# A change to a kernel

A Trainium2 kernel in Tile. Each change is traced through the code before it is run; then its result is given, and at the end why.

## The kernel

This version passes the check below. Parts that the changes do not touch are left out, as marked.

~~~python
import math
from contextlib import ExitStack
import concourse.bass as bass
import concourse.tile as tile
from concourse import mybir
from concourse.bass import ds
from concourse.masks import make_identity
from concourse._compat import with_exitstack
F32 = mybir.dt.float32
BF16 = mybir.dt.bfloat16
I32 = mybir.dt.int32
AF = mybir.ActivationFunctionType
ALU = mybir.AluOpType
AX = mybir.AxisListType
P = 128
CH = 16
ROUND = 16
RING = 64
BINS = 64
NBLK = 512
GT = 4
GL = 2
FAR = float(1 << 21)
NEG = -1e30
HUGE = 3e38
MINIT = -1e25
# ... lines 27 to 32 stand in the diff
RANK = dict(table=0, empty=0, gather=1, attend=1, prepare=2, mask=3, typed=3, late=4, query=1)
PLAN_US = None
GATHER_US = 1.31
HOP_US = 0.12
class When:
    def __init__(self):
        self.us = None
class Lock:
    def __init__(self):
        self.free, self.queue = 0.0, []
    def take(self):
        w = When()
        if self.free is None:
            self.queue.append(w)
        else:
            w.us, self.free = self.free, None
        return w
    def give(self, us):
        if self.queue:
            self.queue.pop(0).us = us
        else:
            self.free = us
class Work:
    def __init__(self, cols, rows=1.0):
        self.cols, self.rows = 4 * cols, rows
class Clock:
    SPAN, RISE, HOLD = 3.413, 0.78, 0.42
    def __init__(self):
        self.window, self.busy, self.full = 0, 0.0, False
    def run(self, us, work):
        window, busy, full = self.window, self.busy, self.full
        left = work.cols * work.rows
        while True:
            w = int(us / self.SPAN)
            if w != window:
                full = w == window + 1 and busy >= (self.HOLD if full else self.RISE) * self.SPAN
                window, busy = w, 0.0
            rate = 2400.0 if full else 1200.0
            took = min(left / rate, (w + 1) * self.SPAN - us + 1e-6)
            us, busy, left = us + took, busy + took, left - took * rate
            if left <= 1e-3:
                break
        late = 0.2 + (1.0 - work.rows) * work.cols / rate
        return us, us + late, (window, busy, full)
class Plan:
    def __init__(self, us=0.0):
        self.free = {e: us for e in ("PE", "DVE", "ACT", "POOL", "SP", "DMA")}
        self.threads, self.born = [], 0
        self.clock = Clock()
    def spawn(self, steps, rank, us=0.0):
        self.born += 1
        t = [rank, self.born, us, steps, None]
        self.threads.append(t)
        self.step(t, None)
# ... lines 87 to 91 left out
    def start(self, t):
        engines, took, needs = t[4]
        us = t[2]
        for x in needs:
            at = x.us if isinstance(x, When) else x
# ... lines 97 to 105 left out
    def run(self):
        while self.threads:
            best = None
            for t in self.threads:
                at = self.start(t)
                if at is not None:
                    key = (at[1], -1 if at[2] == "POOL" and t[0] != RANK["gather"] else t[0], t[1])
                    if best is None or key < best[0]:
                        best = (key, t, at)
            assert best is not None, "the plan is stuck"
            _, t, (end, us, e) = best
            if e == "PE":
                self.free[e], end, state = self.clock.run(us, t[4][1])
                self.clock.window, self.clock.busy, self.clock.full = state
            else:
                self.free[e] = end
            end += HOP_US
            self.step(t, (end, e) if isinstance(t[4][0], tuple) else end)
def dve_us(n):
    return 0.15 + n / 960
def act_us(n):
    return 0.14 + n / 1200
def slot_profile(n, e, tiles):
    lam = e / n
    p, below, tail = math.exp(-lam), 0.0, []
    for s in range(int(4 * lam) + 64):
        below += p
        tail.append(n * (1.0 - below))
        p *= lam / (s + 1)
    out = []
    for t in range(tiles):
        allowed = max(0.02, t * P - 2.0 * math.sqrt(t * P))
        out.append(max(4, next(s for s, x in enumerate(tail) if x <= allowed)))
    return out
@with_exitstack
def gnn_kernel(ctx: ExitStack, tc: tile.TileContext, x, src, dst, etype, ntype, Wk, Wq, Wv, Wa,
               Watt, Wmsg, pri, skip, ln_g, ln_b, ff_w, ff_b, out):
    nc = tc.nc
    N, D = x.shape
    E = src.shape[0]
    L, NT = Wk.shape[:2]
    H, RT, HS = Watt.shape[1:4]
    NTILE = -(-N // P)
    NP = NTILE * P
    KB = NBLK // P
    BL = -(-E // NBLK)
    EC = KB * BL
    EP = P * EC
    ELAST = E - (P - 1) * EC
    assert D == P and H * HS == P and 0 < ELAST <= EC and NTILE < BINS and GT * P == 512
# ... lines 156 to 161 stand in the diff
    SLOTS = sum(profile)
    assert max(profile) + 1 <= RING
    NODST = BINS * P - 1
    dram = ctx.enter_context(tc.tile_pool(name="dram", bufs=1, space=bass.MemoryType.DRAM))
    const = ctx.enter_context(tc.tile_pool(name="const", bufs=1))
    def dtile(name, shape, dt=F32):
        return dram.tile(shape, dt, tag=name, name=name)
    tables = [dtile(f"table{i}", [ROWS, ROW]) for i in range(L)]
    qrows = [dtile(f"qrows{i}", [NP, P]) for i in range(L)]
    posd = dtile("posd", [NP], I32)
    hid = dtile("hid", [NP, P])
    xperm = dtile("xperm", [NP, P])
    tyrow = dtile("tyrow", [NP])
    states = [dtile(f"state{i}", [NP, 2 * H + P]) for i in range(L)]
    recs = dtile("recs", [NP, 4], I32)
    over = dtile("over", [NP, 2], I32)
    dsort = dtile("dsort", [NBLK, BL], I32)
    csort = dtile("csort", [NBLK + 1, BL], I32)
    def ctile(name, shape, dt=F32):
        return const.tile(shape, dt, tag=name, name=name)
    ident = ctile("ident", [P, P])
    make_identity(nc, ident)
    eps = ctile("eps", [P, 1])
    nc.vector.memset(eps, EPS)
    init = ctile("init", [P, 2 * H + P])
    nc.vector.memset(init, 0.0)
    nc.vector.memset(init[:, 0:H], MINIT)
# ... lines 189 to 192 left out
    idx_all = ctile("idx_all", [P, SLOTS], I32)
    pen_all = ctile("pen_all", [P, SLOTS], BF16)
# ... lines 195 to 199 left out
    first = early.enter_context(tc.tile_pool(name="first", bufs=1))
    def load_typed(pool, name, w):
        t = pool.tile([P, NT, P], F32, tag=name, name=name)
        nc.sync.dma_start(out=t, in_=w.rearrange("t d o -> d t o"))
        return t
# ... lines 205 to 211 left out
    def load_project(pool, layer):
        wk, wv = load_typed(pool, "wk", Wk[layer]), load_typed(pool, "wv", Wv[layer])
        wq = load_typed(pool, "wq", Wq[layer])
        bk, bv = load_blocks(pool, "bk", Watt[layer]), load_blocks(pool, "bv", Wmsg[layer])
        pr = pool.tile([P, RT], F32, tag="pr", name="pr")
        for h in range(H):
            nc.sync.dma_start(out=pr[h * HS : (h + 1) * HS], in_=pri[layer, h][None, :].to_broadcast([HS, RT]))
        nc.vector.tensor_scalar(pr, pr, float(HS) ** -0.5, None, op0=ALU.mult)
        nc.vector.tensor_tensor(bk, bk, pr[:, :, None].to_broadcast(list(bk.shape)), op=ALU.mult)
        return wk, wv, wq, bk, bv
# ... lines 222 to 225 left out
    pp = prep.enter_context(tc.tile_pool(name="prep", bufs=1, side="right"))
# ... lines 227 to 236 left out
    before = pp.tile([P, 1], I32, tag="before")
# ... lines 238 to 241 left out
    nc.vector.scalar_tensor_tensor(comb, src_i, float(RT), typ_i, op0=ALU.mult, op1=ALU.add)
# ... lines 243 to 259 left out
    with tc.tile_pool(name="prep_ps", bufs=1, space=bass.MemoryType.PSUM) as pps:
# ... lines 261 to 263 left out
        nc.vector.tensor_reduce(bad, tmp, axis=AX.X, op=ALU.add)
# ... lines 265 to 275 left out
    def run(steps):
        try:
            at = steps.send(None)
            while True:
                at = steps.send((0.0, at[0][0]) if isinstance(at[0], tuple) else 0.0)
        except StopIteration as end:
            return end.value
    def load_group(pool, tag, ap, t0, n, bufs):
        t = pool.tile([P, n, P], F32, tag=f"{tag}{n}", name=tag, bufs=bufs)
        nc.sync.dma_start(out=t, in_=ap[t0 * P : (t0 + n) * P].rearrange("(j p) d -> p j d", p=P))
        return t
# ... lines 287 to 289 left out
        us = yield "PE", Work(n * P), needs
# ... lines 291 to 293 left out
    def typed(pool, tag, xT, types, M, cols, rows, opens, ends, clear, needs):
        ready, busy = [When() for _ in range(NT)], [When() for _ in range(NT)]
        masks, last = {}, [0.0]
        def mask():
            for t in range(NT):
                us = yield "DVE", dve_us(M), [*needs, busy[t - XM] if t >= XM else 0.0]
                xm = pool.tile([P, M], F32, tag=f"{tag}{M}", name=tag, bufs=XM)
                nc.vector.scalar_tensor_tensor(xm, types[:, :M], float(t), xT[:, :M], op0=ALU.is_equal, op1=ALU.mult)
                masks[t], ready[t].us, last[0] = xm, us, us
        plan.spawn(mask(), RANK["mask"])
        for t in range(NT):
            busy[t].us = yield "PE", Work(M * (len(cols) + len(rows))), [ready[t], clear]
            xm = masks.pop(t)
            if t == 0:
                for a in opens:
                    nc.tensor.matmul(a, zeros[:, :P], zeros[:, : a.shape[-1]], start=True, stop=False)
            todo = [(w, acc[:, :M], None) for w, acc in cols]
            todo += [(w, acc[:, c : c + P], slice(c, c + P)) for w, acc in rows for c in range(0, M, P)]
            for i, (w, to, c) in enumerate(todo):
                last_of = t == NT - 1 and i in ends
                if c is None:
                    nc.tensor.matmul(to, w[:, t], xm, start=False, stop=last_of)
                else:
                    nc.tensor.matmul(to, xm[:, c], w[:, t], start=False, stop=last_of)
        return busy[-1].us, last[0]
    def copied(pool, tag, acc, M, bufs, needs):
        us, e = yield ("ACT", "DVE"), (act_us(M), dve_us(M)), needs
        t = pool.tile([P, M], F32, tag=f"{tag}{M}", name=tag, bufs=bufs)
        if e == "ACT":
            nc.scalar.copy(t, acc[:, :M])
        else:
            nc.vector.tensor_copy(t, acc[:, :M])
        return t, us
    emptied = []
    def table_rows(banks, st, kT, vT, j, bk, bv, needs, free):
        nodes = slice(j * P, (j + 1) * P)
        width = 2 * HS
        per = TAB // width
        halves = [[], []]
        for t0 in range(0, RT, per):
            i = 2 * t0 // RT
            filled = halves[i]
            for kv, (cT, blk) in enumerate(((kT, bk), (vT, bv))):
                for g in range(P // width):
                    rows = slice(g * width, (g + 1) * width)
                    us = yield "PE", Work(TAB, width / P), [*needs, *emptied[-len(banks):][:1]]
                    tab = banks[len(emptied) % len(banks)]
                    nc.tensor.matmul(tab, cT[rows, nodes], blk[rows, t0 : t0 + per].rearrange("p t o -> p (t o)"),
                                     start=True, stop=True)
                    c0 = kv * P + g * width
                    done = When()
                    emptied.append(done)
                    filled.append(done)
                    def empty(to=st[:, t0 : t0 + per, c0 : c0 + width], tab=tab, done=done, us=us, i=i):
                        done.us, e = yield ("ACT", "DVE"), (act_us(TAB), dve_us(TAB)), [us, free[i]]
                        (nc.scalar.copy if e == "ACT" else nc.vector.tensor_copy)(
                            to, tab.rearrange("p (t o) -> p t o", o=width))
                    plan.spawn(empty(), RANK["empty"])
        return halves
    xperm_rows = lambda g: xperm[g[0] * P : (g[-1] + 1) * P].rearrange("(j p) d -> p j d", p=P)
    pp = keep.enter_context(tc.tile_pool(name="prep2", bufs=1, side="right"))
    qall = kp.tile([P, NTILE, P], F32, tag="qall", name="qall")
    ap = early.enter_context(tc.tile_pool(name="ap", bufs=2))
    ps = early.enter_context(tc.tile_pool(name="ps", bufs=1, space=bass.MemoryType.PSUM))
# ... lines 358 to 363 left out
    def prepare():
# ... lines 365 to 375 left out
        for t0 in range(0, NC1, CB):
# ... lines 377 to 381 left out
            for k in range(KB):
# ... lines 383 to 385 left out
                got = yield "PE", Work(n * 60), [us]
# ... lines 387 to 389 left out
        us = yield "DVE", 1.0, [got]
# ... lines 391 to 397 left out
        for t0 in range(0, NC1, CB):
# ... lines 399 to 401 left out
            for t in range(n):
                nc.gpsimd.indirect_dma_start(
                    out=part[:, t], out_offset=None, in_=dsort,
                    in_offset=bass.IndirectOffsetOnAxis(ap=blk_i[:, t0 + t : t0 + t + 1], axis=0),
                    bounds_check=NBLK - 1, oob_is_err=False)
# ... lines 407 to 413 left out
            if t0:
                yield "DVE", 0.0, [landed]
                yield from wait
            landed, wait = us + 2.5, count()
        yield "DVE", 0.0, [landed]
        yield from wait
        yield "DVE", 0.3, ()
        nc.vector.scalar_tensor_tensor(begin, blk, float(BL), begin, op0=ALU.mult, op1=ALU.add)
# ... lines 422 to 431 left out
        us = yield "DVE", 0.6, ()
# ... lines 433 to 436 left out
        us = yield "DVE", 0.2, ()
        bin_ = pp.tile([P, NTILE], F32, tag="bin_")
        nc.vector.tensor_scalar(bin_, deg, float(BINS - 1), -1.0, op0=ALU.min, op1=ALU.mult)
        got = yield "POOL", 2.0, ()
# ... lines 441 to 452 left out
        us = yield "DVE", 0.3, ()
# ... lines 454 to 458 left out
        for lhs, to in ((ones_b, total), (upper, ahead)):
            for c0 in range(0, BT, 448):
                us = yield "PE", Work(112), [us]
                n_ps = prep_bank()
                nc.tensor.matmul(n_ps[:, :448], lhs, hot_f[:, c0 : c0 + 448], start=True, stop=True)
                us = yield "ACT", act_us(448), [us]
                nc.scalar.copy(to[:, c0 : c0 + 448], n_ps[:, :448])
        yield "DVE", 2 * dve_us(BT), [us]
        upto = sp.tile([P, BT], F32, tag="upto")
        nc.vector.tensor_tensor_scan(upto, total, total, 0.0, op0=ALU.add, op1=ALU.max)
        yield "DVE", dve_us(BT), ()
        nc.vector.tensor_sub(upto, upto, total)
        yield "DVE", dve_us(BT), ()
        nc.vector.tensor_tensor(upto, upto, ahead, op=ALU.add)
        yield "DVE", dve_us(BT), ()
        nc.vector.tensor_tensor(upto, upto, hot_f, op=ALU.mult)
        yield "DVE", dve_us(BT), ()
        pos_f = pp.tile([P, NTILE], F32, tag="pos_f")
        nc.vector.tensor_reduce(pos_f, upto.rearrange("p (b t) -> p t b", b=BINS), axis=AX.X, op=ALU.add)
        us = yield "DVE", 1.0, ()
        pos = pp.tile([P, NTILE], I32, tag="pos")
        nc.vector.tensor_copy(pos, pos_f)
        nc.vector.tensor_copy(mine[:, :, 0], begin[:, :NTILE])
        nc.vector.tensor_copy(mine[:, :, 1], deg)
        nc.vector.tensor_copy(mine[:, :, 2], nid[:, :NTILE])
        nc.vector.tensor_copy(mine[:, :, 3], nt_i)
# ... lines 485 to 491 stand in the diff
            apart(s, "recs")
        got = yield "SP", 0.4, [got + 2.5]
        nc.sync.dma_start(out=posn, in_=posd.rearrange("(t p) -> p t", p=P))
        placed.us = got + 20.0
        us = yield "SP", 0.4, [us + 2.5]
        nc.sync.dma_start(out=rec, in_=recs.rearrange("(t p) c -> p t c", p=P))
        stage.close()
        sq = stage.enter_context(tc.tile_pool(name="slots", bufs=1, side="right"))
        us = yield "DVE", 0.3, [us + 8.0]
        deg_p = sq.tile([P, NTILE], F32, tag="deg_p")
        nc.vector.tensor_copy(deg_p, rec[:, :, 1])
        ty = sq.tile([P, NTILE], F32, tag="ty")
        nc.vector.tensor_copy(ty, rec[:, :, 3])
        yield "DVE", 1.7, ()
        nc.vector.memset(idx_all, 0)
        got = yield "POOL", 0.5, [us]
        slot = sq.tile([P, RING], F32, tag="slot")
        nc.gpsimd.iota(slot, pattern=[[1, RING]], base=0, channel_multiplier=0, allow_small_or_imprecise_dtypes=True)
        for g in WIDE:
            n = len(g)
            xg = sq.tile([P, GT, P], F32, tag="xg", name="xg", bufs=2)
            if g[-1] == NTILE - 1:
# ... lines 514 to 520 stand in the diff
                    bounds_check=N - 1, oob_is_err=False)
            yield "SP", 0.4, [us + 2.5]
            nc.sync.dma_start(out=xperm_rows(g), in_=xg[:, :n])
        empty = sq.tile([P, SLOTS], F32, tag="empty")
        for t in range(NTILE):
            span = slice(offset[t], offset[t] + profile[t])
            us = yield "POOL", GATHER_US, ()
            nc.gpsimd.indirect_dma_start(
                out=idx_all[:, span], out_offset=None, in_=csort,
                in_offset=bass.IndirectOffsetOnAxis(ap=rec[:, t, 0:1], axis=1),
                bounds_check=EP - 1, oob_is_err=False)
            yield "DVE", 0.2, [got]
            nc.vector.tensor_scalar(empty[:, span], slot[:, : profile[t]], deg_p[:, t : t + 1], None, op0=ALU.is_ge)
        yield "DVE", dve_us(SLOTS), ()
        nc.vector.tensor_scalar(pen_all, empty, -HUGE, HUGE, op0=ALU.mult, op1=ALU.add)
        yield "DVE", dve_us(SLOTS), ()
        nc.vector.scalar_tensor_tensor(pen_all, empty, NEG, pen_all, op0=ALU.mult, op1=ALU.add)
        many = sq.tile([P, NTILE], F32, tag="many")
        for t in range(NTILE):
            if t % 8 == 0:
                yield "DVE", 0.5, ()
            nc.vector.memset(many[:, t : t + 1], float(profile[t]))
        us = yield "DVE", 0.8, ()
        nc.vector.tensor_tensor(ov[:, :, 0], rec[:, :, 0], many, op=ALU.add)
# ... lines 545 to 547 left out
        us = yield "PE", Work(P), [us]
# ... lines 549 to 575 left out
        us = yield "DVE", dve_us(NTILE * NT), ()
# ... lines 577 to 600 left out
    wk, wv, wq, bk, bv = w0
    st = first.tile([P, RT, ROW], F32, tag="st", name="st")
# ... lines 603 to 605 left out
    HALF = GL * P
    def bank(pool, name):
        return pool.tile([P, GT * P], F32, tag=name, name=name)
    tabs, kv, xb, aq = [bank(ps, f"tab{i}") for i in range(4)], bank(ps, "kv"), bank(ps, "xb"), bank(ps, "aq")
    def load_nodes(n0, n):
        t = ap.tile([P, GL, P], F32, tag="rows", name="rows", bufs=3)
# ... lines 612 to 616 left out
        if full < n:
            left = N - n0 - full * P
            nc.sync.dma_start(out=t[:left, full], in_=x[n0 + full * P : N])
        return t
    def first_typed():
        read = []
        for i, g in enumerate(GROUPS):
            n0, n = g[0] * P, len(g)
            M = n * P
            got = yield "SP", 0.9, read[-3:][:1] if i > 2 else ()
            rows = load_nodes(n0, n)
# ... lines 628 to 635 left out
    def one_typed(i, rows, ti, got):
        g = GROUPS[i]
        n = len(g)
        M = n * P
        us = yield "DVE", dve_us(M), [got] + ([masked_at[i - 2]] if i > 1 else [])
        tf = ap.tile([P, HALF], F32, tag="types", name="types")
        nc.vector.tensor_copy(tf[:, :M], ti[:, :M])
        xT, us = yield from transposed(xb, rows, n, [got] + ([masked_at[i - 1]] if i else []))
        end, masked_at[i].us = yield from typed(
            ap, "xm", xT, tf, M, [(wk, kv[:, :HALF]), (wv, kv[:, HALF:])], [(wq, aq)],
            [kv, aq[:, :M]], (1, n + 1), queried[i - 1] if i else 0.0, [us])
        if i > 1:
            yield "SP", 0.0, [used[i - 2]]
        kT, ks = yield from copied(ap, "kT", kv[:, :HALF], M, 2, [end])
        vT, vs = yield from copied(ap, "vT", kv[:, HALF:], M, 2, [end])
        columns[i] = kT, vT
        made[i].us = max(ks, vs)
        us, e = yield ("ACT", "DVE"), (act_us(M), dve_us(M)), [end]
# ... lines 654 to 657 left out
    def first_tables():
        free = [0.0, 0.0]
        for i, g in enumerate(GROUPS):
            yield "SP", 0.0, [made[i]]
            kT, vT = columns[i]
            for j, t in enumerate(g):
                dest = tables[0][t * P * RT : (t + 1) * P * RT].rearrange("(p t) c -> p t c", t=RT)
                halves = yield from table_rows(tabs, st, kT, vT, j, bk, bv, [made[i]], free)
                free = [When(), When()]
                for c in range(2):
                    plan.spawn(send(dest, c, halves[c], free[c]), 0)
            used[i].us = plan.free["PE"]
    def send(dest, c, filled, done):
        us = yield "SP", 0.8, filled
        for s0 in (c * RT // 2, c * RT // 2 + RT // 4):
            nc.sync.dma_start(out=dest[:, s0 : s0 + RT // 4], in_=st[:, s0 : s0 + RT // 4])
        done.us = (yield "DMA", 5.4, [us]) + 2.0
    def first_queries():
        for i, g in enumerate(GROUPS):
            for t in g:
                yield "POOL", GATHER_US, [placed, queried[i]]
                s = nc.gpsimd.indirect_dma_start(
                    out=qrows[0], out_offset=bass.IndirectOffsetOnAxis(ap=posn[:, t : t + 1], axis=0),
                    in_=qall[:, t], in_offset=None, bounds_check=NP - 1, oob_is_err=False)
                apart(s, "qrows")
    plan = Plan()
    with tc.manual_schedule():
        plan.spawn(first_typed(), RANK["typed"])
        plan.spawn(first_tables(), RANK["table"])
        plan.spawn(prepare(), RANK["prepare"])
        plan.spawn(first_queries(), RANK["late"])
        plan.run()
# ... lines 690 to 718 stand in the diff
        got += 2.5
        s0, sc = 0, None
        for r in pieces:
            m = r.stop - r.start
            kk = ring[:, r, :P]
            us = yield "DVE", dve_us(m * P), [*landed[s0 : s0 + m], *needs]
            if sc is None:
                sc = sb[:, : (n + 1) * H].rearrange("p (s h) -> p s h", h=H)
            nc.vector.tensor_tensor(kk, kk, q[:, None, :].to_broadcast([P, m, P]), op=ALU.mult)
            yield "DVE", dve_us(m * P), ()
            nc.vector.tensor_reduce(sc[:, s0 : s0 + m], kk.rearrange("p s (h d) -> p s h d", h=H), axis=AX.X, op=ALU.add)
            s0 += m
        read.us = us
        yield "DVE", 3 * dve_us(n * H) + 0.2, [got]
        nc.vector.tensor_tensor(sc[:, :n], sc[:, :n], pen[:, :n, None].to_broadcast([P, n, H]), op=ALU.min)
        nc.vector.tensor_copy(sc[:, n], state[:, :H])
        top = bp.tile([P, H], F32, tag="top", name="top")
        nc.vector.tensor_reduce(top, sc.rearrange("p s h -> p h s"), axis=AX.X, op=ALU.max)
        us = yield "DVE", dve_us(n * H), ()
# ... lines 738 to 779 stand in the diff
            nc.sync.dma_start(out=over.rearrange("(t p) c -> p t c", p=P), in_=low)
            with tc.For_i(0, NP, P) as n0:
                lo = bp.tile([P, 2], I32, tag="lo", name="lo")
                nc.sync.dma_start(out=lo, in_=over[ds(n0, P)])
                wi = bp.tile([P, ROUND], I32, tag="wi", name="wi")
                nc.vector.memset(wi, 0)
                nc.gpsimd.indirect_dma_start(
                    out=wi, out_offset=None, in_=csort,
                    in_offset=bass.IndirectOffsetOnAxis(ap=lo[:, 0:1], axis=1), bounds_check=EP - 1, oob_is_err=False)
                lo_f = bp.tile([P, 1], F32, tag="lo_f", name="lo_f")
                nc.vector.tensor_copy(lo_f, lo[:, 1:2])
                no = bp.tile([P, ROUND], F32, tag="no", name="no")
                nc.gpsimd.iota(no, pattern=[[1, ROUND]], base=0, channel_multiplier=0,
                               allow_small_or_imprecise_dtypes=True)
                nc.vector.tensor_scalar(no, no, lo_f, None, op0=ALU.is_ge)
                limit = bp.tile([P, ROUND], F32, tag="limit", name="limit")
                nc.vector.tensor_scalar(limit, no, -HUGE, HUGE, op0=ALU.mult, op1=ALU.add)
                nc.vector.scalar_tensor_tensor(no, no, NEG, limit, op0=ALU.mult, op1=ALU.add)
# ... lines 798 to 862 stand in the diff
        yield "SP", 0.4, needs
# ... lines 864 to 917 stand in the diff
            s = nc.gpsimd.indirect_dma_start(
                out=out, out_offset=bass.IndirectOffsetOnAxis(ap=rec[:, t, 2:3], axis=0), in_=o[:, j], in_offset=None,
# ... lines 920 to 948 stand in the diff
        def free(m, us):
            for s in range(freed_to[0], freed_to[0] + m):
                freed[s].us = us
# ... lines 952 to 982 stand in the diff
                us = yield "DVE", 0.4 + dve_us(P), ()
                nc.vector.tensor_scalar(den, den, 1e-30, None, op0=ALU.max)
# ... lines 985 to 1003 stand in the diff
            tc.tile_pool(name="cnt_ps", bufs=1, space=bass.MemoryType.PSUM) as cps:
        def tl(name, cols, dt=F32):
            return cp.tile([P, cols], dt, tag=name, name=name)
        lanes = tl("lanes", P)
        nc.gpsimd.iota(lanes, pattern=[[1, P]], base=0, channel_multiplier=0,
                       allow_small_or_imprecise_dtypes=True)
        part = tl("part", 1)
        nc.gpsimd.iota(part, pattern=[[1, 1]], base=0, channel_multiplier=1,
# ... lines 1012 to 1021 left out
        def split(c):
            d_i = tl("d_i", 1, I32)
            nc.vector.tensor_copy(d_i, dst_i[:, ds(c, 1)])
            d_f = tl("d_f", 1)
            nc.vector.tensor_copy(d_f, d_i)
            lo_i = tl("lo_i", 1, I32)
            nc.vector.tensor_scalar(lo_i, d_i, P - 1, None, op0=ALU.bitwise_and)
            hi_i = tl("hi_i", 1, I32)
# ... lines 1030 to 1064 left out
        sums = tl("sums", NTILE)
# ... lines 1066 to 1071 left out
        nc.vector.tensor_tensor_scan(starts, none, sums, 0.0, op0=ALU.add, op1=ALU.add)
# ... lines 1073 to 1076 left out
        with tc.For_i(0, EC, 1) as c:
            d_f, oh_lo, oh_hi = split(c)
            to = tl("to", 1)
# ... lines 1080 to 1095 left out
def kernel(**inputs):
# ... lines 1097 to 1103 left out
    for name in _INS:
        a = _np.ascontiguousarray(inputs[name])
        arrays[f"in_{name}_dram"] = a
        args.append(nc.dram_tensor(f"in_{name}_dram", a.shape, _mybir.dt.from_np(a.dtype), kind="ExternalInput").ap())
    args.append(nc.dram_tensor("out_0_dram", inputs["x"].shape, F32, kind="ExternalOutput").ap())
# ... lines 1109 to 1112 left out
~~~

## The check

Each version is built for the chip and then run in the instruction-level simulator with its race detector on. The run must end, and the outputs must be finite and agree with the reference within bounds. A version can fail by a data race, a semaphore race, a deadlock, NaN or inf, wrong values, a read of memory that it has not written, or a refusal by the build. The simulator fills memory that was never written with NaN and refuses most reads of bytes that still belong to an earlier tile. Tile gives a tile its slot at its first write; tiles of one tag take their slots in the order in which the code first writes them, while other ready work may be reordered; a deadlock over slots is found when the kernel is built.

## Change 1, to the kernel above

~~~diff
--- before.py
+++ after.py
@@ -27,6 +27,10 @@
 EPS = 1e-5
 XM = 4
 MARGIN = 8.0
+RECS_US = 3.3
+XG_US = 2.4
+RINGS = (64, 96)
+XML = (4, 16)
 LATE = 40.0
 TAB = 512
 GS = 4
@@ -156,6 +160,11 @@
     ROWS = NP * RT
     ROW = 2 * P
     GROUPS = [list(range(a, min(a + GL, NTILE))) for a in range(0, NTILE, GL)]
+    LAST, a = [], 0
+    for n in [GT] * ((NTILE - 9) // GT) + [GT - 1] * ((NTILE - 9) % GT // 3) + [3, 2, 2, 1, 1]:
+        LAST.append(list(range(a, a + n)))
+        a += n
+    assert a == NTILE
     WIDE = [list(range(a, min(a + GT, NTILE))) for a in range(0, NTILE, GT)]
     profile = slot_profile(N, E, NTILE)
     offset = [sum(profile[:t]) for t in range(NTILE)]
@@ -485,7 +494,7 @@
         got = yield "SP", 0.4, [us]
         nc.sync.dma_start(out=posd.rearrange("(p t) -> p t", t=NTILE), in_=pos)
         for t in range(NTILE):
-            us = yield "POOL", GATHER_US, [us]
+            us = yield "POOL", RECS_US, [us]
             s = nc.gpsimd.indirect_dma_start(
                 out=recs, out_offset=bass.IndirectOffsetOnAxis(ap=pos[:, t : t + 1], axis=0),
                 in_=mine[:, t], in_offset=None, bounds_check=NP - 1, oob_is_err=False)
@@ -514,7 +523,7 @@
                 yield "DVE", 0.5, ()
                 nc.vector.memset(xg, 0.0)
             for j, t in enumerate(g):
-                us = yield "POOL", GATHER_US, ()
+                us = yield "POOL", XG_US, ()
                 nc.gpsimd.indirect_dma_start(
                     out=xg[:, j], out_offset=None, in_=x,
                     in_offset=bass.IndirectOffsetOnAxis(ap=rec[:, t, 2:3], axis=0),
@@ -690,29 +699,26 @@
     keep.close()
     early.close()
     ps = ctx.enter_context(tc.tile_pool(name="psl", bufs=1, space=bass.MemoryType.PSUM))
-    tabs, kv, xb, aq = [bank(ps, f"tab{i}") for i in range(3)], bank(ps, "kv"), bank(ps, "xb"), bank(ps, "aq")
-    sums, sb = bank(ps, "sums"), bank(ps, "sb")
+    tabs, ak, av, aq = [bank(ps, f"tab{i}") for i in range(3)], bank(ps, "ak"), bank(ps, "av"), bank(ps, "aq")
+    xb, sb = bank(ps, "xb"), bank(ps, "sb")
     QC = GT * P - P
-    wp = ctx.enter_context(tc.tile_pool(name="wp", bufs=1))
-    st = wp.tile([P, RT, ROW], F32, tag="st", name="st")
     g_bc = [rows_bc(f"g{i}", ln_g[i]) for i in range(L)]
     b_bc = [rows_bc(f"b{i}", ln_b[i]) for i in range(L)]
     fb_bc = rows_bc("fb", ff_b)
     fw = ctile("fw", [P, P])
     nc.sync.dma_start(out=fw, in_=ff_w)
-    rp = ctx.enter_context(tc.tile_pool(name="ring", bufs=1, side="right"))
-    ring = rp.tile([P, RING, ROW], F32, tag="ring", name="ring")
-    low = rp.tile([P, NTILE, 2], I32, tag="low", name="low")
+    low = ctile("low", [P, NTILE, 2], I32)
     bp = ctx.enter_context(tc.tile_pool(name="bp", bufs=2))
-    fp = ctx.enter_context(tc.tile_pool(name="fp", bufs=1))
-    def gather(layer, idx, s, place):
+    NG = len(LAST)
+    group_of = {t: i for i, g in enumerate(LAST) for t in g}
+    def gather(layer, ring, idx, s, place):
         nc.gpsimd.indirect_dma_start(
             out=ring[:, place], out_offset=None, in_=tables[layer],
             in_offset=bass.IndirectOffsetOnAxis(ap=idx[:, s : s + 1], axis=0),
             bounds_check=ROWS - 1, oob_is_err=False)
     def heads(t):
         return t.rearrange("p (h d) -> p h d", h=H)
-    def attend(pieces, pen, n, q, before, acc, landed, free, needs, read):
+    def attend(ring, pieces, pen, n, q, before, acc, landed, free, needs, read):
         got = yield "SP", 0.4, ()
         state = bp.tile([P, 2 * H + P], F32, tag="state", name="state")
         nc.sync.dma_start(out=state, in_=before)
@@ -738,42 +744,30 @@
         nc.vector.tensor_tensor(sc, sc, top[:, None, :].to_broadcast([P, n + 1, H]), op=ALU.subtract)
         exped = yield "ACT", act_us(n * H) + 1.28, [us]
         nc.scalar.activation(sc, sc, AF.Exp)
-        s0 = held = 0
-        left, fresh = [], True
+        yield "DVE", dve_us(n * H) + 0.7, [exped]
         den = bp.tile([P, H], F32, tag="den", name="den")
-        for r in pieces:
-            m = r.stop - r.start
-            vv = ring[:, r, P:]
-            us = yield "DVE", dve_us(m * P), [exped]
-            nc.vector.tensor_tensor(
-                vv.rearrange("p s (h d) -> p s h d", h=H), vv.rearrange("p s (h d) -> p s h d", h=H),
-                sc[:, s0 : s0 + m, :, None].to_broadcast([P, m, H, HS]), op=ALU.mult)
-            left += [slice(c, min(c + GS, r.stop)) for c in range(r.start, r.stop, GS)]
-            if m >= GS or not fresh:
-                left.sort(key=lambda c: c.start - c.stop)
-                summed = yield "PE", Work(sum(c.stop - c.start for c in left) * P), [us]
-                for c in left:
-                    nc.tensor.matmul(sums[:, : (c.stop - c.start) * P], ident, ring[:, c, P:],
-                                     start=fresh, stop=(c is left[-1] and s0 + m == n))
-                    fresh = False
-                left = []
-            s0 += m
-            held += m
-            if not left:
-                free(held, summed)
-                held = 0
-        yield "DVE", dve_us(n * H) + 0.7, [exped]
         nc.vector.tensor_reduce(den, sc[:, :n].rearrange("p s h -> p h s"), axis=AX.X, op=ALU.add)
         nc.vector.tensor_tensor(state[:, H : 2 * H], state[:, H : 2 * H], sc[:, n], op=ALU.mult)
         nc.vector.tensor_tensor(den, den, state[:, H : 2 * H], op=ALU.add)
         nc.vector.tensor_tensor(heads(acc), heads(state[:, 2 * H :]),
                                 sc[:, n, :, None].to_broadcast([P, H, HS]), op=ALU.mult)
-        us = yield "DVE", dve_us(GS * P) + 0.25, [summed]
         add = bp.tile([P, P], F32, tag="add", name="add")
-        nc.vector.tensor_reduce(add, sums.rearrange("p (j c) -> p c j", j=GS), axis=AX.X, op=ALU.add)
-        nc.vector.tensor_tensor(acc, acc, add, op=ALU.add)
+        s0 = 0
+        for r in pieces:
+            m = r.stop - r.start
+            vv = ring[:, r, P:]
+            yield "DVE", dve_us(m * P), ()
+            nc.vector.tensor_tensor(
+                vv.rearrange("p s (h d) -> p s h d", h=H), vv.rearrange("p s (h d) -> p s h d", h=H),
+                sc[:, s0 : s0 + m, :, None].to_broadcast([P, m, H, HS]), op=ALU.mult)
+            us = yield "DVE", 0.1 + m * P * 0.00172, ()
+            nc.vector.tensor_reduce(add, vv.rearrange("p s c -> p c s"), axis=AX.X, op=ALU.add)
+            free(m, us)
+            yield "DVE", dve_us(P), ()
+            nc.vector.tensor_tensor(acc, acc, add, op=ALU.add)
+            s0 += m
         return top, den
-    def attend_over(layer):
+    def attend_over(layer, ring):
         rounds = nc.values_load(n_over[0:1, 0:1], min_val=0, max_val=E // ROUND + 1)
         nc.vector.tensor_copy(low, ov)
         with tc.For_i(0, rounds, 1):
@@ -798,65 +792,96 @@
                 q = bp.tile([P, P], F32, tag="qs", name="qs", bufs=1)
                 nc.sync.dma_start(out=q, in_=qrows[layer][ds(n0, P)])
                 for i in range(ROUND):
-                    gather(layer, wi, i, i)
+                    gather(layer, ring, wi, i, i)
                 after = bp.tile([P, 2 * H + P], F32, tag="after", name="after", bufs=1)
-                top, den = run(attend([slice(0, ROUND)], no, ROUND, q, states[layer][ds(n0, P)],
+                top, den = run(attend(ring, [slice(0, ROUND)], no, ROUND, q, states[layer][ds(n0, P)],
                                       after[:, 2 * H :], [0.0] * ROUND, lambda m, us: None, (), When()))
                 nc.vector.tensor_copy(after[:, :H], top)
                 nc.vector.tensor_copy(after[:, H : 2 * H], den)
                 nc.sync.dma_start(out=states[layer][ds(n0, P)], in_=after)
             nc.vector.tensor_scalar(low[:, :, 0], low[:, :, 0], float(ROUND), None, op0=ALU.add)
             nc.vector.tensor_scalar(low[:, :, 1], low[:, :, 1], float(-ROUND), None, op0=ALU.add)
-    def norm(h, n):
+    def typed_cols(fp, xm_bufs, xT, types, M, maps, needs):
+        ready, busy = [When() for _ in range(NT)], [When() for _ in range(NT)]
+        masks = {}
+        def mask():
+            for t in range(NT):
+                us = yield "DVE", dve_us(M), [*needs, busy[t - xm_bufs] if t >= xm_bufs else 0.0]
+                xm = fp.tile([P, GT * P], F32, tag="xm", name="xm", bufs=xm_bufs)
+                nc.vector.scalar_tensor_tensor(xm[:, :M], types[:, :M], float(t), xT[:, :M], op0=ALU.is_equal, op1=ALU.mult)
+                masks[t], ready[t].us = xm, us
+        plan.spawn(mask(), RANK["mask"])
+        for t in range(NT):
+            busy[t].us = yield "PE", Work(M * len(maps)), [ready[t]]
+            xm = masks.pop(t)
+            for w, to in maps:
+                nc.tensor.matmul(to[:, :M], w[:, t], xm[:, :M], start=(t == 0), stop=(t == NT - 1))
+        return busy[-1].us
+    def copied4(fp, tag, acc, M, needs):
+        us, e = yield ("ACT", "DVE"), (act_us(M), dve_us(M)), needs
+        t = fp.tile([P, GT * P], F32, tag=tag, name=tag)
+        if e == "ACT":
+            nc.scalar.copy(t[:, :M], acc[:, :M])
+        else:
+            nc.vector.tensor_copy(t[:, :M], acc[:, :M])
+        return t, us
+    def turned(t, cT, n, needs):
+        us = yield "PE", Work(n * P), needs
+        for j in range(n):
+            nc.tensor.transpose(t[:, j * P : (j + 1) * P], cT[:, j * P : (j + 1) * P], ident)
+        return us
+    def norm(fp, h, n):
         us = yield "DVE", n * 0.55, ()
-        mv = fp.tile([P, GL, 2], F32, tag="mv", name="mv", bufs=2)
+        mv = fp.tile([P, GT, 2], F32, tag="mv", name="mv")
         for j in range(n):
             bst = fp.tile([P, 6], F32, tag="bst", name="bst", bufs=2)
             nc.vector.bn_stats(bst, h[:, j])
             nc.vector.bn_aggr(mv[:, j], bst)
         us = yield "ACT", 1.6, [us]
-        rs = fp.tile([P, GL], F32, tag="rs", name="rs", bufs=2)
+        rs = fp.tile([P, GT], F32, tag="rs", name="rs")
         nc.scalar.activation(rs[:, :n], mv[:, :n, 1], AF.Sqrt, bias=eps)
         us = yield "DVE", 0.2 + n * dve_us(P), [us]
         nc.vector.reciprocal(rs[:, :n], rs[:, :n])
         for j in range(n):
             nc.vector.tensor_scalar(h[:, j], h[:, j], mv[:, j, 0:1], rs[:, j : j + 1], op0=ALU.subtract, op1=ALU.mult)
         return us
-    NG = len(GROUPS)
-    def behind(layer, i, hag, fetched, needs, weights, wa, at):
-        g = GROUPS[i]
+    def load4(fp, tag, ap, t0, n, bufs):
+        t = fp.tile([P, GT, P], F32, tag=tag, name=tag, bufs=bufs)
+        nc.sync.dma_start(out=t[:, :n], in_=ap[t0 * P : (t0 + n) * P].rearrange("(j p) d -> p j d", p=P))
+        return t
+    def behind(fp, layer, i, hag, fetched, needs, weights, wa, at):
+        g = LAST[i]
         t0, n = g[0], len(g)
         M = n * P
         turn = locks["m"].take()
         xs, types, got = fetched
         xT, us = yield from transposed(xb, hag, n, [*needs, turn])
         at["hag"][i].us = us
-        y = aq[:, :HALF]
-        us, _ = yield from typed(fp, "xm", xT, types, M, [], [(wa, y)], [y[:, :M]], (n - 1,), 0.0, [us, got])
-        y3 = y.rearrange("p (j m) -> p j m", j=GL)[:, :n]
-        us = yield "ACT", act_us(M) + 1.28, [us] + ([at["h"][i - 2]] if i > 1 else [])
-        h = fp.tile([P, n, P], F32, tag=f"h{n}", name="h", bufs=2)
+        us = yield from typed_cols(fp, XML[layer], xT, types, M, [(wa, aq)], [us, got])
+        yT, us = yield from copied4(fp, "yT", aq, M, [us])
+        us = yield from turned(xb, yT, n, [us])
+        y3 = xb.rearrange("p (j m) -> p j m", j=GT)[:, :n]
+        us = yield "ACT", act_us(M) + 1.28, [us] + ([at["h"][i - 1]] if i else [])
+        h = fp.tile([P, GT, P], F32, tag="h", name="h")[:, :n]
         nc.scalar.activation(h, y3, AF.Tanh, scale=0.5)
         us = yield "DVE", dve_us(M), [us]
         nc.vector.scalar_tensor_tensor(h, h, 1.0, y3, op0=ALU.add, op1=ALU.mult)
-        locks["m"].give(us)
         for j, t in enumerate(g):
             xs_us = yield "ACT", 0.3, [got]
             nc.scalar.activation(xs[:, j], xs[:, j], AF.Copy, scale=beta[layer][:, t : t + 1])
             us = yield "DVE", dve_us(P), [us, xs_us]
             nc.vector.scalar_tensor_tensor(h[:, j], h[:, j], alpha[layer][:, t : t + 1], xs[:, j], op0=ALU.mult, op1=ALU.add)
-        yield from norm(h, n)
+        yield from norm(fp, h, n)
         yield "DVE", dve_us(M), ()
         nc.vector.tensor_tensor(h, h, g_bc[layer][:, None, :].to_broadcast([P, n, P]), op=ALU.mult)
         us = yield "DVE", dve_us(M), ()
         nc.vector.tensor_tensor(h, h, b_bc[layer][:, None, :].to_broadcast([P, n, P]), op=ALU.add)
-        turn = locks["m"].take()
         if layer == L - 1:
-            yield from head(i, h, [us, turn], at)
+            yield from head(fp, i, h, [us], at)
         else:
-            yield from project(i, h, types, weights, [us, turn], at)
-    def project(i, h, types, weights, needs, at):
-        g = GROUPS[i]
+            yield from project(fp, i, h, types, weights, [us], at)
+    def project(fp, i, h, types, weights, needs, at):
+        g = LAST[i]
         t0, n = g[0], len(g)
         M = n * P
         wk, wv, wq, bk, bv = weights
@@ -864,54 +889,54 @@
         nc.sync.dma_start(out=hid[t0 * P : t0 * P + M].rearrange("(j p) d -> p j d", p=P), in_=h)
         xT, us = yield from transposed(xb, h, n, needs)
         at["h"][i].us = us + 2.0
-        ak, av = kv[:, :HALF], kv[:, HALF:]
-        end, _ = yield from typed(fp, "xm", xT, types, M, [(wk, ak), (wv, av)], [(wq, aq)],
-                                [kv, aq[:, :M]], (1, n + 1), 0.0, [us])
-        if i > 1:
-            yield "SP", 0.0, [at["table"][i - 2]]
-        kT, ks = yield from copied(fp, "kT", ak, M, 2, [end])
-        vT, vs = yield from copied(fp, "vT", av, M, 2, [end])
-        q, qs = yield from copied(fp, "q", aq, M, 2, [end])
-        locks["m"].give(max(ks, vs, qs))
+        end = yield from typed_cols(fp, XML[0], xT, types, M, [(wk, ak), (wv, av), (wq, aq)], [us])
+        if i:
+            yield "SP", 0.0, [at["read"][i - 1]]
+        kT, ks = yield from copied4(fp, "kT", ak, M, [end])
+        vT, vs = yield from copied4(fp, "vT", av, M, [end])
         plan.spawn(next_tables(i, kT, vT, bk, bv, max(ks, vs), at), RANK["table"])
+        qT, us = yield from copied4(fp, "yT", aq, M, [end])
+        us = yield from turned(xb, qT, n, [us])
+        q, qs = yield from copied4(fp, "q", xb, M, [us])
+        locks["m"].give(qs)
         yield "SP", 0.4, [qs]
         nc.sync.dma_start(out=qrows[1][t0 * P : t0 * P + M].rearrange("(j p) d -> p j d", p=P),
-                          in_=q.rearrange("p (j d) -> p j d", d=P))
+                          in_=q.rearrange("p (j d) -> p j d", d=P)[:, :n])
     def next_tables(i, kT, vT, bk, bv, us, at):
         by_node = tables[1].rearrange("(n t) c -> n (t c)", t=RT)
         turn = locks["s"].take()
-        for j, t in enumerate(GROUPS[i]):
-            halves = yield from table_rows(tabs, st, kT, vT, j, bk, bv, [us, turn], [at["st"]] * 2)
+        for j, t in enumerate(LAST[i]):
+            halves = yield from table_rows(tabs, at["rows"], kT, vT, j, bk, bv, [us, turn], [at["st"]] * 2)
+            at["read"][i].us = plan.free["PE"] if j == len(LAST[i]) - 1 else None
             us = yield "SP", 0.0, halves[0] + halves[1]
             us = yield "POOL", GATHER_US, [us + (MARGIN if i + 2 < NG else 0.0)]
             s = nc.gpsimd.indirect_dma_start(
                 out=by_node, out_offset=bass.IndirectOffsetOnAxis(ap=rec[:, t, 2:3], axis=0),
-                in_=st.rearrange("p t c -> p (t c)"), in_offset=None, bounds_check=NP - 1, oob_is_err=False)
+                in_=at["rows"].rearrange("p t c -> p (t c)"), in_offset=None, bounds_check=NP - 1, oob_is_err=False)
             apart(s, "by_node")
             at["st"] = us + 16.0
-        at["table"][i].us = us
         locks["s"].give(us - MARGIN)
-    def head(i, h, needs, at):
-        g = GROUPS[i]
+    def head(fp, i, h, needs, at):
+        g = LAST[i]
         t0, n = g[0], len(g)
         M = n * P
         xT, us = yield from transposed(xb, h, n, needs)
         at["h"][i].us = us
-        oT, us = yield from copied(fp, "kT", xT, M, 2, [us])
-        us = yield "PE", Work(M), [us]
-        z = kv[:, :HALF]
+        oT, us = yield from copied4(fp, "kT", xT, M, [us])
+        locks["m"].give(us)
+        us = yield "PE", Work(M), [us] + ([at["z"][i - 1]] if i else [])
         for j in range(n):
-            nc.tensor.matmul(z[:, j * P : (j + 1) * P], oT[:, j * P : (j + 1) * P], fw, start=True, stop=True)
-        got = yield "SP", 0.4, ()
-        res = load_group(fp, "res", xperm, t0, n, 2)
-        us = yield "DVE", dve_us(M), [us] + ([at["out"][i - 3]] if i > 2 else [])
-        o = fp.tile([P, n, P], F32, tag=f"o{n}", name="o", bufs=3)
-        nc.vector.tensor_tensor(o, z.rearrange("p (j m) -> p j m", j=GL)[:, :n],
+            nc.tensor.matmul(av[:, j * P : (j + 1) * P], oT[:, j * P : (j + 1) * P], fw, start=True, stop=True)
+        got = yield "SP", 0.4, [at["out"][i - 2]] if i > 1 else ()
+        res = load4(fp, "res", xperm, t0, n, 2)
+        us = yield "DVE", dve_us(M), [us] + ([at["out"][i - 2]] if i > 1 else [])
+        o = fp.tile([P, GT, P], F32, tag="o", name="o", bufs=2)[:, :n]
+        nc.vector.tensor_tensor(o, av.rearrange("p (j m) -> p j m", j=GT)[:, :n],
                                 fb_bc[:, None, :].to_broadcast([P, n, P]), op=ALU.add)
-        locks["m"].give(us)
+        at["z"][i].us = us
         yield "DVE", dve_us(M), [got + 3.0]
-        nc.vector.tensor_tensor(o, o, res, op=ALU.add)
-        us = yield from norm(o, n)
+        nc.vector.tensor_tensor(o, o, res[:, :n], op=ALU.add)
+        us = yield from norm(fp, o, n)
         us += LATE if i + 2 < NG else 1.3
         for j, t in enumerate(g):
             us = yield "POOL", GATHER_US, [us]
@@ -920,29 +945,31 @@
                 bounds_check=N - 1, oob_is_err=False)
             apart(s, "out")
         at["out"][i].us = us + 2.5
-    def queries(rows, t, read, to, ready):
+    def queries(rows, j, t, read, to, ready):
         us = yield "ACT", act_us(P), [rows[1], read]
-        q = sb[:, QC:] if (profile[t] + 1) * H <= QC else kv[:, :P]
-        nc.scalar.copy(q, rows[0][:, t % GL])
+        q = sb[:, QC:] if (profile[t] + 1) * H <= QC else ak[:, :P]
+        nc.scalar.copy(q, rows[0][:, j])
         to[t] = q
         ready.us = us
-    pieces = []
-    for t in range(NTILE):
-        a, b, mine_ = offset[t], offset[t] + profile[t], []
-        while a < b:
-            m = min(b - a, CH, RING - a % RING)
-            mine_.append(slice(a % RING, a % RING + m))
-            a += m
-        pieces.append(mine_)
-    def gathers(layer, landed, freed):
+    def cut(size):
+        pieces = []
+        for t in range(NTILE):
+            a, b, mine_ = offset[t], offset[t] + profile[t], []
+            while a < b:
+                m = min(b - a, CH, size - a % size)
+                mine_.append(slice(a % size, a % size + m))
+                a += m
+            pieces.append(mine_)
+        return pieces
+    def gathers(layer, ring, size, landed, freed):
         for s in range(SLOTS):
-            us = yield "POOL", GATHER_US, [freed[s - RING]] if s >= RING else []
-            gather(layer, idx_all, s, s % RING)
+            us = yield "POOL", GATHER_US, [freed[s - size]] if s >= size else []
+            gather(layer, ring, idx_all, s, s % size)
             on_pool[0] = None
             landed[s].us = us + 2.5
-    def attends(layer, weights, wa, landed, freed):
-        at = {c: [When() for _ in GROUPS] for c in ("hag", "h", "table", "out")}
-        at["st"] = 0.0
+    def attends(fp, layer, ring, pieces, st, weights, wa, landed, freed):
+        at = {c: [When() for _ in LAST] for c in ("hag", "h", "read", "out", "z")}
+        at["st"], at["rows"] = 0.0, st
         qs, ready, read = {}, [When() for _ in range(NTILE)], [When() for _ in range(NTILE)]
         rows, past = {}, [When() for _ in range(NTILE)]
         freed_to = [0]
@@ -952,31 +979,32 @@
             freed_to[0] += m
         def load_rows(i):
             us = yield "SP", 0.4, ()
-            rows[i] = load_group(fp, "qr", qrows[layer], GROUPS[i][0], len(GROUPS[i]), 2), us + 3.0
+            rows[i] = load4(fp, "qr", qrows[layer], LAST[i][0], len(LAST[i]), 2), us + 3.0
         def ask(t):
-            plan.spawn(queries(rows[t // GL], t, (read[t - 1] if (profile[t - 1] + 1) * H <= QC else past[t - 1]) if t else 0.0,
-                               qs, ready[t]), RANK["query"],
-                       plan.free["DVE"])
+            i = group_of[t]
+            plan.spawn(queries(rows[i], t - LAST[i][0], t,
+                               (read[t - 1] if (profile[t - 1] + 1) * H <= QC else past[t - 1]) if t else 0.0,
+                               qs, ready[t]), RANK["query"], plan.free["DVE"])
         yield from load_rows(0)
         ask(0)
-        for i, g in enumerate(GROUPS):
-            if i > 2:
-                yield "SP", 0.0, [at["hag"][i - 3]]
+        for i, g in enumerate(LAST):
+            if i > 1:
+                yield "SP", 0.0, [at["hag"][i - 2]]
             n = len(g)
-            hag = fp.tile([P, n, P], F32, tag=f"hag{n}", name="hag", bufs=3)
+            hag = fp.tile([P, GT, P], F32, tag="hag", name="hag", bufs=2)
             for j, t in enumerate(g):
                 if t + 1 < NTILE:
-                    if (t + 1) % GL == 0:
+                    if group_of[t + 1] != i:
                         yield from load_rows(i + 1)
                     ask(t + 1)
                 if j == n - 1:
-                    got = yield "SP", 0.9, ()
-                    xs = load_group(fp, "xs", hid if layer else xperm, g[0], n, 3)
-                    types = fp.tile([P, n * P], F32, tag=f"types{n}", name="types", bufs=3)
-                    nc.sync.dma_start(out=types, in_=tyrow[ds(g[0] * P, n * P)][None, :].to_broadcast([P, n * P]))
+                    got = yield "SP", 0.9, [at["h"][i - 2]] if i > 1 else ()
+                    xs = load4(fp, "xs", hid if layer else xperm, g[0], n, 2)
+                    types = fp.tile([P, GT * P], F32, tag="types", name="types", bufs=2)
+                    nc.sync.dma_start(out=types[:, : n * P], in_=tyrow[ds(g[0] * P, n * P)][None, :].to_broadcast([P, n * P]))
                 span = slice(offset[t], offset[t] + profile[t])
                 yield "SP", 0.0, [ready[t]]
-                _, den = yield from attend(pieces[t], pen_all[:, span], profile[t], qs[t],
+                _, den = yield from attend(ring, pieces[t], pen_all[:, span], profile[t], qs[t],
                                            states[layer][t * P : (t + 1) * P], hag[:, j], landed[span], free, [ready[t]],
                                            read[t])
                 past[t].us = plan.free["DVE"]
@@ -985,19 +1013,25 @@
                 nc.vector.reciprocal(den, den)
                 nc.vector.tensor_tensor(heads(hag[:, j]), heads(hag[:, j]),
                                         den[:, :, None].to_broadcast([P, H, HS]), op=ALU.mult)
-            plan.spawn(behind(layer, i, hag, (xs, types, got + 3.0), [us], weights, wa, at), RANK["typed"], us)
+            plan.spawn(behind(fp, layer, i, hag, (xs, types, got + 3.0), [us], weights, wa, at), RANK["typed"], us)
     for layer in range(L):
-        locks = {c: Lock() for c in "sm"}
-        emptied.clear()
-        attend_over(layer)
-        wa = load_typed(wp, "wa", Wa[layer])
-        weights = None if layer == L - 1 else load_project(wp, layer + 1)
-        landed, freed = [When() for _ in range(SLOTS)], [When() for _ in range(SLOTS)]
-        plan = Plan()
-        with tc.manual_schedule():
-            plan.spawn(gathers(layer, landed, freed), RANK["gather"])
-            plan.spawn(attends(layer, weights, wa, landed, freed), RANK["attend"])
-            plan.run()
+        last = layer == L - 1
+        with tc.tile_pool(name=f"wp{layer}", bufs=1) as wp, tc.tile_pool(name=f"fp{layer}", bufs=1) as fp, \
+                tc.tile_pool(name=f"ring{layer}", bufs=1, side="right") as rp:
+            locks = {c: Lock() for c in "sm"}
+            emptied.clear()
+            size = RINGS[layer]
+            ring = rp.tile([P, size, ROW], F32, tag="ring", name="ring")
+            attend_over(layer, ring)
+            wa = load_typed(wp, "wa", Wa[layer])
+            weights = None if last else load_project(wp, layer + 1)
+            st = None if last else wp.tile([P, RT, ROW], F32, tag="st", name="st")
+            landed, freed = [When() for _ in range(SLOTS)], [When() for _ in range(SLOTS)]
+            plan = Plan()
+            with tc.manual_schedule():
+                plan.spawn(gathers(layer, ring, size, landed, freed), RANK["gather"])
+                plan.spawn(attends(fp, layer, ring, cut(size), st, weights, wa, landed, freed), RANK["attend"])
+                plan.run()
 def sort_edges(tc, ident, dst_i, comb, dsort, csort, EC, NTILE, N, EP):
     nc = tc.nc
     with tc.tile_pool(name="cnt", bufs=1, side="right") as cp, \
~~~

### Trace

1. Hunks in order. Constants `RECS_US`, `XG_US`, `RINGS`, `XML`. `LAST` groups of 4, then 3, 2, 2, 1, 1. New plan costs only for recs and xg. PSUM pool `psl`: `sums` and `kv` go, `ak`, `av` come. `wp`, `fp` and `ring` become per-layer pools; `low` moves to const. `attend` loses its PE sum for a DVE reduction. New `typed_cols`, `copied4`, `turned`, `load4`; tags `h`, `mv`, `rs`, `kT`, `vT`, `q` drop to one buffer, `hag`, `types`, `xs`, `o` to two. New waits `read`, `z`.

2. Does `LAST` cover the tiles? With r = (NTILE-9)%4, the sum is 9 + 4*((NTILE-9)//4) + 3*(r//3). r = 0 and r = 3 give NTILE; r = 1 or 2 trips `assert a == NTILE`. NTILE comes from x.shape, which is not printed, so the assert is an open but small risk.

3. PSUM space: 3 tabs, `ak`, `av`, `aq`, `xb`, `sb` are eight [P, 512] fp32 banks of 2 KiB. The Trainium skill gives eight banks per partition, so exactly full. `early.close()` precedes them, as it did for the eight banks before.

4. SBUF, layer 1: ring 96*256*4 = 96 KiB; xm 16*2 = 32 KiB; hag, xs, types, qr, res, o at 4 KiB each make 24; yT, h, kT 6. That is about 158 KiB plus `wa`, bp and const. Layer 0: ring 64, xm 8, two-buffer tags 16, yT/h/kT/vT/q 10, then `st` and weights. The full total cannot be formed, since RT, NT and SLOTS are not printed; roughly 50 KiB remains in layer 1 for `wa`, bp and const.

5. Is `attend` still right? The state row is scaled into `acc`, then per piece `vv` is multiplied by `sc[:, s0 : s0 + m]` and reduced over s into `add`, and added into `acc`. For 40 slots the pieces are 16, 16, 8, less any wrap at the ring end; s0 runs 0, 16, 32. The sum equals the old PE one. `add` is rewritten only after the DVE add that reads it, and Tile orders that. `free(m, us)` comes after the reduction, the last reader of the slots, is issued, and total m is n. `cut(size)` and `s % size` use the same size, so places agree: slot 96 in layer 1 lands at 0 and waits `freed[0]`.

6. `typed_cols`: the first matmul into each of `ak`, `av`, `aq` is `start=(t == 0)` over M columns, the rest accumulate; each group owns its bank, so no other start clears it. w[:, t] as lhsT gives [feature, node]. `turned` then gives [node, feature] in `xb`. Are the masks still reading `xT` when `xb` is overwritten? `typed_cols` returns after the last matmul, whose mask was issued, so the transposes follow the mask reads in code order and Tile orders them. `y3` reads of `xb` precede `transposed(xb, h, ...)`, likewise.

7. Lock m: taken in `behind`, no longer given after tanh, given once in `project` or in `head`. Every group takes it and gives it once. No second `take` remains, so there is no self-wait. `project` waits `read[i - 1]` while holding m; `next_tables` of i-1 needs only lock s, PE, evacuation and POOL, so it progresses.

8. One-buffer tags, slot by slot. `yT`: used twice under m, each time read by `turned` before the next allocation. `h`: waits `at["h"][i - 1]`, set after h's transposes; the `hid` DMA is issued earlier. `kT`, `vT`: wait `read[i - 1]`, set only when j is the last tile, after all table matmuls; until then `None`, which keeps the waiter parked. `q`: bufs 1, its DMA is issued after `locks["m"].give(qs)` with one short SP yield, while the next copy to `q` is a whole projection away.

9. Two-buffer tags. `hag`: waits `hag[i - 2]`, set after its transposes. `qr`: group i-1's queries have all been issued since each attend awaits `ready[t]`. `res` and `o`: wait `out[i - 2]`, set after the scatters. `xs` and `types` wait `h[i - 2]`. Is `types` finished by then? In layer 0 `project` sets `at["h"][i].us = us + 2.0` before its own masks, which read `types`. So a `types` load could be issued before the last masks of group i-2. For it to lock, the attend's DVE read of `state`, queued behind that load on SP, must be issued before those masks.

10. Trip for the tail, group sizes 2, 1, 1: the last group needs h of the 2-tile group. If that wait binds, attends itself is parked until us + 2.0, then pays 0.9 on SP; masks of 256 columns cost 0.42 each with four buffers, so a handful go out first. The state-dependent attend step also comes after the key products. For a 4-tile group, masks are 0.68 each, but a whole group's attention lies between. The old code had no such wait on h. It closes by time, not by dependency.

11. `mv` and `rs` drop to one buffer while `norm` is called from both `behind` and `head`. In layer 0 m covers it. In layer 1, `head` gives m after the `oT` copy, so `norm(fp, h, n)` of group i+1 could allocate `mv` before `norm(fp, o, n)` of group i has issued its `tensor_scalar` reads; that would be a DVE wait on a later DVE instruction. From the give: head i needs z, two adds and then its norm, some 3 to 6 us; group i+1 must first transpose, mask NT times, copy, turn, and apply tanh (1.28 plus), about 8 us or more. A delay enters head through `out[i - 2]` with `LATE` = 40. In the tail, group NG-2 waits out of NG-4, roughly three tiles of attention earlier, so the windows come near each other. The overlap window is only about 3 us, and the plan is deterministic; the profile numbers to settle it are not printed.

12. `oT` in the one-buffer `kT` of layer 1: head i's z matmuls need `z[i - 1]`; the next copy comes a whole `behind` later. `av` is rewritten only after `z[i - 1]`, set after the DVE read. The query fallback moves from `kv` to `ak`; in layer 1 nothing else writes `ak`, and in layer 0 the fallback needs (profile+1)*H above 384, only early large tiles if any, before the first projection.

13. Names and operands: `at["rows"]` is `st`, None only in the last layer where `next_tables` is not run. `wa`, `weights` and `ring` are made before use. No GpSimd operand lies in PSUM: scatters read SBUF tiles. Each new DVE instruction takes at most one PSUM tensor input. Partial tiles such as `yT[:, :M]`, `hag[:, :n]` and `q[..., :n]` are read only where written.

14. Weighing: the arithmetic and bank ownership hold. The riskiest accesses are `mv` with one buffer in layer 1, resting on m's hand-over plus the longer path through `typed_cols`, and `types` in layer 0, resting on the `us + 2.0` slack. Either would be a slot deadlock if the plan placed them badly; both look ordered in the likely plan. The forecast is a pass, with a deadlock over slots as the main alternative.

Verdict before the run: it passes the check (chance of passing: 66 in 100).

### Result

The version deadlocked.

~~~text
DeadlockException: Deadlock detected!
Tile types_16126 (needed by I-16127, InstDMACopy from kernel.py::1004) is waiting for a slot of tag 'types' (without tag= or offset=, a tile's tag is its name) of pool 'fp0' (bufs=2); all of that tag's slots are held by types_15371, types_15757.
If the tiles on a line above must be live at the same time, raise bufs= for their tag or give some of them another tag.
  line 1143, in kernel: with _tile.TileContext(nc) as tc:
~~~

## Trying a fix

Step 9 found it: `types_15371` and `types_15757` fill both `types` slots of `fp0` when I-16127, the load at line 1004, comes up, since `project` sets `h[i - 2]` before its masks are issued. The wait must cover those masks. Time-only hand-overs of `mv`, `rs`, `kT` and `q` are mended alike.

~~~diff
--- before.py
+++ after.py
@@ -833,5 +833,5 @@
     def norm(fp, h, n):
         us = yield "DVE", n * 0.55, ()
-        mv = fp.tile([P, GT, 2], F32, tag="mv", name="mv")
+        mv = fp.tile([P, GT, 2], F32, tag="mv", name="mv", bufs=2)
         for j in range(n):
             bst = fp.tile([P, 6], F32, tag="bst", name="bst", bufs=2)
@@ -839,5 +839,5 @@
             nc.vector.bn_aggr(mv[:, j], bst)
         us = yield "ACT", 1.6, [us]
-        rs = fp.tile([P, GT], F32, tag="rs", name="rs")
+        rs = fp.tile([P, GT], F32, tag="rs", name="rs", bufs=2)
         nc.scalar.activation(rs[:, :n], mv[:, :n, 1], AF.Sqrt, bias=eps)
         us = yield "DVE", 0.2 + n * dve_us(P), [us]
@@ -889,6 +889,6 @@
         nc.sync.dma_start(out=hid[t0 * P : t0 * P + M].rearrange("(j p) d -> p j d", p=P), in_=h)
         xT, us = yield from transposed(xb, h, n, needs)
-        at["h"][i].us = us + 2.0
         end = yield from typed_cols(fp, XML[0], xT, types, M, [(wk, ak), (wv, av), (wq, aq)], [us])
+        at["h"][i].us = max(us + 2.0, end)
         if i:
             yield "SP", 0.0, [at["read"][i - 1]]
@@ -899,8 +899,8 @@
         us = yield from turned(xb, qT, n, [us])
         q, qs = yield from copied4(fp, "q", xb, M, [us])
-        locks["m"].give(qs)
         yield "SP", 0.4, [qs]
         nc.sync.dma_start(out=qrows[1][t0 * P : t0 * P + M].rearrange("(j p) d -> p j d", p=P),
                           in_=q.rearrange("p (j d) -> p j d", d=P)[:, :n])
+        locks["m"].give(qs)
     def next_tables(i, kT, vT, bk, bv, us, at):
         by_node = tables[1].rearrange("(n t) c -> n (t c)", t=RT)
@@ -923,5 +923,5 @@
         xT, us = yield from transposed(xb, h, n, needs)
         at["h"][i].us = us
-        oT, us = yield from copied4(fp, "kT", xT, M, [us])
+        oT, us = yield from copied4(fp, "kT", xT, M, [us] + ([at["z"][i - 1]] if i else []))
         locks["m"].give(us)
         us = yield "PE", Work(M), [us] + ([at["z"][i - 1]] if i else [])
@@ -935,7 +935,8 @@
                                 fb_bc[:, None, :].to_broadcast([P, n, P]), op=ALU.add)
         at["z"][i].us = us
-        yield "DVE", dve_us(M), [got + 3.0]
+        yield "DVE", dve_us(M), [got + 3.0] + ([at["normed"][i - 1]] if i else [])
         nc.vector.tensor_tensor(o, o, res[:, :n], op=ALU.add)
         us = yield from norm(fp, o, n)
+        at["normed"][i].us = us
         us += LATE if i + 2 < NG else 1.3
         for j, t in enumerate(g):
@@ -969,5 +970,5 @@
             landed[s].us = us + 2.5
     def attends(fp, layer, ring, pieces, st, weights, wa, landed, freed):
-        at = {c: [When() for _ in LAST] for c in ("hag", "h", "read", "out", "z")}
+        at = {c: [When() for _ in LAST] for c in ("hag", "h", "read", "out", "z", "normed")}
         at["st"], at["rows"] = 0.0, st
         qs, ready, read = {}, [When() for _ in range(NTILE)], [When() for _ in range(NTILE)]
~~~

`typed_cols` returns only after its last mask is issued, so the third `types` load now follows every reader of the oldest tile. The next `behind` needs lock m before `h`, so the later mark adds no cycle there. `z` and `normed` depend on earlier groups only. The second `mv` and `rs` buffers cost under 100 bytes per partition. A left-out helper or a fault hidden in the last layer remains the main risk; a pass is likely. Chance of passing: 79 in 100.

The patched version passed the check.

The run shows that the patch as a whole removes the fault for the check; nothing was run on a chip. Of its hunks, only the moved `h` mark orders the `types` load after the projection masks. `xs` is loaded in the same step and waits for the later mark too, though its last reader comes earlier. The hunks for `mv`, `rs`, `kT` and `q` add order or buffers that no run tested alone. The `ak` fallback in `queries` still rests on its tiles being early ones, before the first projection.

## Why change 1 failed

The rule that decides comes from the message: a tile waits for a free slot of its tag. The last reader of the tile it replaces must therefore not sit behind anything that waits for the load. The message names the load and the tiles that hold the slots, not the rest of the cycle; step 9 gives the likely one, through the read of `state`. Before the change `types` had three buffers. The wait on `at["hag"][i - 3]` did not cover the projection masks either, but the third buffer let a tile live for one group more, in groups of at most two tiles.

On a chip. The build stops while the instructions are being ordered, so no program exists and nothing reaches a chip.

The trace in hindsight. Step 9 asked the right question, and step 10 closed it wrongly: "It closes by time, not by dependency." It counted the masks at their DVE cost, 0.68 us for four tiles, and left out the PE pace. With four `xm` buffers in layer 0, each mask from the fifth on waits for `busy[t - xm_bufs]`; `NT` is not printed, so how many such masks there are is open. The PE work per type is 4 * 512 * 3 = 6144 columns for a four-tile group, 2.56 us at the full rate, which `us + 2.0` does not cover.

Nor does a whole group's attention have to lie between: where `at["h"][i - 2]` binds, the load goes out as soon as that mark allows, and the attention of the group's last tile follows at once. Comparing the line that sets `at["h"]` with the next line, which still passes `types`, had shown the gap in step 9.

Step 14 ranked `mv` first and called both places ordered. The message named `types`; no message named `mv`, so that worry was not shown to be a fault.

To carry over. When a change lowers `bufs` and gates a tile's reload on a time mark, check that the mark is set after the tile's last reader has been issued, not after an earlier step plus a constant. A gap closed only by planned time needs every engine that paces the readers counted.
